# A change to a kernel

A Trainium2 kernel in Tile for eight cores. Each change is traced through the code before it is run; then its result is given, and at the end why.

## The inputs

From the reference program:

~~~python
kernel_name = 'mk_flamingo_gated_d1_seqx_r8_e5e71d'
~~~

The reference program's inputs, by name, type and shape, before any split over the cores:

~~~text
x: bfloat16 [32, 128, 128]
ctx_2048: bfloat16 [32, 128, 256]
mask_BxS2_fk1: bfloat16 [32, 128]
g_xattn: bfloat16 [1]
g_ffn: bfloat16 [1]
L0_xattn_W_src: bfloat16 [256, 256]
L0_xattn_b_src: bfloat16 [256]
L0_xattn_W_tgt: bfloat16 [128, 128]
L0_xattn_b_tgt: bfloat16 [128]
L0_xattn_W_out: bfloat16 [128, 256]
L0_xattn_b_out: bfloat16 [128]
L0_ffn_router_w: bfloat16 [8, 128]
L0_ffn_w1: bfloat16 [8, 128, 512]
L0_ffn_w2: bfloat16 [8, 512, 128]
~~~

## The kernel

This version passes the check below.

~~~python
import concourse.bass as bass
from concourse import mybir
from concourse.libnrt import (
    TRN2_NUM_CORES_PER_NODE,
    PhysicalAddress,
    get_dma_mask_from_physical,
    logical_to_physical_core_id,
)
BF = mybir.dt.bfloat16
F32 = mybir.dt.float32
I32 = mybir.dt.int32
AF = mybir.ActivationFunctionType
OP = mybir.AluOpType
AX = mybir.AxisListType
ALL = ("core_a", "core_b", "hbm")
NEG = -30000.0
NB = 4
def input_shard_spec():
    return {
        "x": (ALL, None, None),
        "ctx_2048": (ALL, None, None),
        "mask_BxS2_fk1": (ALL, None),
    }
def kernel(tc, ins, outs):
    nc = tc.nc
    out = outs[0][:, :, :]
    ins = {k: (v[:] if len(v.shape) == 1 else v[tuple(slice(None) for _ in v.shape)]) for k, v in ins.items()}
    with (
        tc.manual_schedule(),
        tc.sbuf_pool(name="const", bufs=1) as cp,
        tc.sbuf_pool(name="work", bufs=2) as wp,
        tc.tile_pool(name="land", bufs=1, space=bass.MemoryType.DRAM) as lp,
    ):
        body(tc, nc, out, ins, cp, wp, lp)
def body(tc, nc, out, ins, cp, wp, lp):
    mm = nc.tensor.matmul
    tr = nc.tensor.transpose
    def mt(dst, src):
        mm(dst, src, ident[:], start=True, stop=True)
    pools = {"l": lp}
    def s1(dt=F32):
        return pools["a"].tile([128, 512 if dt == F32 else 1024], dt, name="s1", bufs=4)
    def sm(dt=F32):
        return pools["b"].tile([128, 512 if dt == F32 else 1024], dt, name="sm", bufs=4)
    def big():
        return pools["c"].tile([128, 2, 2, 2, 128], F32, name="big", bufs=2)
    x_all = cp.tile([128, 2, 2, 128], BF, name="x_all")
    x_sb = [x_all[:, g] for g in range(2)]
    ctx_sb = cp.tile([128, NB, 256], BF, name="ctx_sb")
    ws_sb = cp.tile([128, 2, 256], BF, name="ws_sb")
    wt_sb = cp.tile([128, 128], BF, name="wt_sb")
    wo_sb = cp.tile([128, 256], BF, name="wo_sb")
    rowsK = cp.tile([128, 128], BF, name="rowsK")
    rowsB = cp.tile([128, 128], BF, name="rowsB")
    rowsT = cp.tile([128, 2], BF, name="rowsT")
    dum = cp.tile([128, 128], BF, name="dum")
    ident = cp.tile([128, 128], BF, name="ident")
    par = cp.tile([128, 2], F32, name="par")
    tmb = cp.tile([128, NB, 128], BF, name="tmb")
    tmq = cp.tile([128, 2, 2, 2, 128], BF, name="tmq")
    ones = cp.tile([128, 128], BF, name="ones")
    epsc = cp.tile([128, 1], F32, name="epsc")
    mhalf = cp.tile([128, 2], F32, name="mhalf")
    w1_sb = [cp.tile([128, 2, 512], BF, name=f"w1_{i}") for i in range(4)]
    w2_sb = [cp.tile([128, 2, 4, 128], BF, name=f"w2_{i}") for i in range(4)]
    wsb = cp.tile([128, 512], BF, name="wsb")
    wtT = cp.tile([128, 128], BF, name="wtT")
    cT = cp.tile([128, 2, NB, 128], BF, name="cT")
    colK = cp.tile([128, 3], F32, name="colK")
    mbias = cp.tile([128, NB], F32, name="mbias")
    KT = cp.tile([128, NB, 128], BF, name="KT")
    V = cp.tile([128, NB, 8, 17], BF, name="V")
    xnT = [cp.tile([128, 256], BF, name=f"xnT{g}") for g in range(2)]
    QE = [cp.tile([128, 2, 2, 128], BF, name=f"QE{g}") for g in range(2)]
    rwT = cp.tile([128, 8], BF, name="rwT")
    gt = cp.tile([128, 2], F32, name="gt")
    rowsG = cp.tile([128, 128], BF, name="rowsG")
    woG = cp.tile([128, 256], BF, name="woG")
    x2nT = [cp.tile([128, 256], BF, name=f"x2nT{g}") for g in range(2)]
    acc = [cp.tile([128, 2, 128], F32, name=f"acc{g}") for g in range(2)]
    perm = cp.tile([128, 257], BF, name="perm")
    land = pools["l"].tile([2, 8, 128, 128], BF, name="land")
    odd = cp.tile([128, 2, 128], F32, name="odd")
    cw = [cp.tile([128, 2, 8], F32, name=f"cw{g}") for g in range(2)]
    bad = cp.tile([128, 32], BF, name="bad")
    rda = cp.tile([128, 32], F32, name="rda")
    mine = [cp.tile([128, 260], BF, name="mine0"), cp.tile([128, 256], BF, name="mine1")]
    every = [cp.tile([128, 8, 260], BF, name="every0")]
    unsafe = cp.tile([1, 1], I32, name="unsafe")
    nc.vector.memset(dum[:], 0.0)
    nc.vector.memset(rowsK[:], 0.0)
    nc.vector.memset(rowsB[:], 0.0)
    nc.vector.memset(rowsT[:], 0.0)
    nc.vector.memset(epsc[:], 1e-5)
    nc.vector.memset(mhalf[:], -0.5)
    nc.vector.memset(ones[:], 1.0)
    nc.sync.dma_start(
        out=x_all[:].rearrange("p g i d -> p g (i d)"),
        in_=ins["x"].rearrange("(g b) (q i) d -> (b q) g (i d)", g=2, i=2),
    )
    nc.sync.dma_start(out=ctx_sb[:], in_=ins["ctx_2048"].rearrange("b s f -> s b f"))
    nc.scalar.preload_act_table_set("natural_log_exp_and_others")
    nc.sync.dma_start(out=ws_sb[:], in_=ins["L0_xattn_W_src"].rearrange("(k o) f -> o k f", o=128))
    nc.sync.dma_start(out=wt_sb[:], in_=ins["L0_xattn_W_tgt"])
    nc.sync.dma_start(
        out=tmb[:].rearrange("p b t -> p (b t)"),
        in_=ins["mask_BxS2_fk1"].rearrange("b t -> (b t)").unsqueeze(0).broadcast_to([128, NB * 128]),
    )
    nc.sync.dma_start(out=rowsK[0:2, :], in_=ins["L0_xattn_b_src"].rearrange("(k p) -> k p", p=128))
    nc.sync.dma_start(out=rowsK[2:3, :], in_=ins["L0_xattn_b_tgt"].unsqueeze(0))
    nc.sync.dma_start(out=rowsT[0:1, 0:1], in_=ins["g_xattn"].unsqueeze(0))
    nc.sync.dma_start(out=rowsT[0:1, 1:2], in_=ins["g_ffn"].unsqueeze(0))
    nc.sync.dma_start(out=wo_sb[:], in_=ins["L0_xattn_W_out"])
    nc.sync.dma_start(out=rowsB[0:1, :], in_=ins["L0_xattn_b_out"].unsqueeze(0))
    nc.sync.dma_start(out=rowsB[1:9, :], in_=ins["L0_ffn_router_w"])
    for i in range(4):
        es = slice(2 * i, 2 * i + 2)
        nc.sync.dma_start(out=w1_sb[i][:], in_=ins["L0_ffn_w1"][es].rearrange("e d h -> d e h"))
        nc.sync.dma_start(out=w2_sb[i][:], in_=ins["L0_ffn_w2"][es].rearrange("e (p c) d -> p e c d", c=4))
    nc.gpsimd.memset(ident[:], 0.0)
    nc.gpsimd.affine_select(
        out=ident[:], in_=ident[:], compare_op=OP.not_equal, fill=1.0, base=0,
        pattern=[[-1, 128]], channel_multiplier=1,
    )
    nc.vector.tensor_reduce(par[:, 0:1], ident[:].rearrange("p (i k d) -> p k i d", k=2, d=16)[:, 0], axis=AX.XY, op=OP.add)
    nc.gpsimd.tensor_scalar(par[:, 1:2], par[:, 0:1], -0.25, 0.25, op0=OP.mult, op1=OP.add)
    nc.gpsimd.tensor_scalar_mul(par[:, 0:1], par[:, 0:1], 0.25)
    nc.gpsimd.memset(perm[:], 0.0)
    nc.gpsimd.affine_select(
        out=perm[:], in_=perm[:], compare_op=OP.not_equal, fill=1.0, base=1,
        pattern=[[-1, 257]], channel_multiplier=2,
    )
    nc.gpsimd.memset(V[:, :, :, 16], 1.0)
    nc.gpsimd.memset(mine[0][:], 0.0)
    def parity_mask(g, k, eng):
        eng.tensor_scalar_mul(
            tmq[:, g, k].rearrange("p i t -> p (i t)"),
            tmb[:, 2 * g:2 * g + 2].rearrange("p i t -> p (i t)"), par[:, k:k + 1],
        )
    parity_mask(0, 1, nc.gpsimd)
    def filler(n, t, w=512):
        for _ in range(n):
            mm(
                t[:, 0:w], dum[:], dum[:].unsqueeze(1).broadcast_to([128, w // 128, 128]),
                start=True, stop=True,
            )
    def stats(src0, src1, mv):
        sts = [wp.tile([128, 6], F32, name="st", bufs=4) for _ in range(2)]
        for st, src in zip(sts, (src0, src1)):
            nc.vector.bn_stats(st[:], src)
        for i in range(2):
            nc.vector.bn_aggr(mv[:, i, :], sts[i][:])
    def rstd_ln(mv):
        ln = wp.tile([128, 2], F32, name="ln")
        nc.scalar.activation(ln[:], mv[:, :, 1], AF.Ln, bias=epsc[:])
        return ln
    def rstd_act(mv):
        return rstd_exp(rstd_ln(mv))
    def rstd_exp(ln):
        rs = wp.tile([128, 2], F32, name="rs")
        nc.scalar.activation(rs[:], ln[:], AF.Exp, scale=-0.5)
        return rs
    def rstd_pool(mv):
        ve = wp.tile([128, 2], F32, name="ve")
        nc.vector.tensor_scalar_add(ve[:], mv[:, :, 1], 1e-5)
        rs = wp.tile([128, 2], F32, name="rs")
        nc.gpsimd.tensor_tensor(rs[:], ve[:], mhalf[:], op=OP.pow)
        return rs
    def ln1_half(g, xn, i, eng):
        eng.tensor_scalar(
            xn[:, i, :], x_sb[g][:, i, :], mvs[g][:, i, 0:1], rss[g][:, i:i + 1], op0=OP.subtract, op1=OP.mult
        )
    def ln1(g, eng):
        xn = wp.tile([128, 2, 128], BF, name="xn")
        for i in range(2):
            ln1_half(g, xn, i, eng)
        return xn
    def ln1_T(g, xn, px):
        for i in range(2):
            mt(px[:, i * 128:(i + 1) * 128], xn[:, i, :])
    def ln1_copy(g, px, copy):
        copy(
            xnT[g][:].rearrange("d (p i) -> d i p", i=2), px[:, 0:256].rearrange("d (i p) -> d i p", i=2)
        )
    def tok(g, i):
        return slice(i, None, 2) if g == 0 else slice(i * 128, i * 128 + 128)
    def q_proj(g):
        pq = sm()
        mm(pq[:, 0:256], wtT[:], xnT[g][:], start=True, stop=True)
        return pq
    def q_evac(g, pq, i):
        nc.vector.scalar_tensor_tensor(
            QE[g][:, :, i, :], pq.unsqueeze(1).broadcast_to([128, 2, 128]), colK[:, 2:3],
            tmq[:, g, :, i, :], op0=OP.add, op1=OP.mult,
        )
    def wsT(j, k):
        o = (k * 2 + j) * 128
        return wsb[:, o:o + 128]
    phase_b = tc.psum_pool(name="psb", bufs=4)
    pools["b"] = phase_b.__enter__()
    phase_a = tc.psum_pool(name="psa", bufs=4)
    pools["a"] = phase_a.__enter__()
    pd = s1()
    filler(6, pd)
    mvs = [wp.tile([128, 2, 2], F32, name=f"mv_{g}") for g in range(2)]
    rss = [None, None]
    stats(x_sb[0][:, 0, :], x_sb[0][:, 1, :], mvs[0])
    rss[0] = rstd_act(mvs[0])
    stats(x_sb[1][:, 0, :], x_sb[1][:, 1, :], mvs[1])
    filler(1, pd, 256)
    xn0 = ln1(0, nc.vector)
    def ctx_T(g, pc, js=range(2)):
        for j in js:
            for i in range(2):
                o = (j * 2 + i) * 128
                mm(
                    pc[:, o:o + 128], ctx_sb[:, 2 * g + i, j * 128:(j + 1) * 128], ident[:], start=True, stop=True
                )
        return pc
    def ctx_copy(g, pc):
        nc.scalar.copy(cT[:, :, 2 * g:2 * g + 2, :], pc[:].rearrange("p (j b s) -> p j b s", j=2, b=2))
    def k_proj(g, pk):
        for j in range(2):
            mm(
                pk[:, 0:256], wsT(j, 0), cT[:, j, 2 * g:2 * g + 2].rearrange("p b s -> p (b s)"),
                start=(j == 0), stop=(j == 1),
            )
    def k_evac(g, pk):
        nc.scalar.activation(
            KT[:, 2 * g:2 * g + 2, :].rearrange("p b s -> p (b s)"), pk[:, 0:256], AF.Identity, bias=colK[:, 0:1]
        )
    pcA = s1()
    ctx_T(0, pcA)
    ctx_copy(0, pcA)
    px0 = sm()
    pt = sm(BF)
    pw = sm()
    for j in range(2):
        mm(pw[:, j * 128:j * 128 + 128], ws_sb[:, 0, j * 128:(j + 1) * 128], ident[:], start=True, stop=True)
    nc.scalar.copy(wsb[:, 0:256], pw[:, 0:256])
    rss[1] = rstd_act(mvs[1])
    pcB = sm()
    ctx_T(1, pcB, (0,))
    tr(pt[:, 0:128], wt_sb[:], ident[:])
    nc.vector.tensor_copy(wtT[:], pt[:, 0:128])
    parity_mask(0, 0, nc.vector)
    ln1_T(0, xn0, px0)
    for b in range(2):
        nc.vector.tensor_copy(
            xnT[0][:, b * 128:b * 128 + 128].rearrange("d (p i) -> d i p", i=2),
            px0[:, 0:256].rearrange("d (i b p) -> d b i p", i=2, b=2)[:, b],
        )
    xn1 = wp.tile([128, 2, 128], BF, name="xn")
    ln1_half(1, xn1, 0, nc.gpsimd)
    parity_mask(1, 1, nc.gpsimd)
    parity_mask(1, 0, nc.gpsimd)
    pcol = s1()
    mm(pcol[:, 0:3], rowsK[:], ident[:, 0:3], start=True, stop=True)
    for b in range(NB):
        mm(pcol[:, 3 + b:4 + b], tmb[:, b, :], ident[:, 0:1], start=True, stop=True)
    nc.vector.tensor_copy(colK[:], pcol[:, 0:3])
    nc.vector.tensor_scalar(mbias[:], pcol[:, 3:3 + NB], 0.0, NEG, op0=OP.is_equal, op1=OP.mult)
    ctx_T(1, pcB, (1,))
    pkA = [s1(), pd]
    pqA = []
    for b in range(2):
        for j in range(2):
            mm(pkA[b][:, 0:128], wsT(j, 0), cT[:, j, b, :], start=(j == 0), stop=(j == 1))
        nc.scalar.activation(KT[:, b, :], pkA[b][:, 0:128], AF.Identity, bias=colK[:, 0:1])
        pqA.append(sm())
        mm(pqA[b][:, 0:128], wtT[:], xnT[0][:, b * 128:b * 128 + 128], start=True, stop=True)
    mm(pcol[:, 8:10], ident[:, 0:1].broadcast_to([128, 128]), rowsT[:], start=True, stop=True)
    nc.scalar.activation(gt[:], pcol[:, 8:10], AF.Exp, scale=2.0)
    ctx_copy(1, pcB)
    pw2 = sm(BF)
    for j in range(2):
        tr(pw2[:, j * 128:j * 128 + 128], ws_sb[:, 1, j * 128:(j + 1) * 128], ident[:])
    q_evac(0, pqA[0][:, 0:128], 0)
    q_evac(0, pqA[1][:, 0:128], 1)
    phase_a.__exit__(None, None, None)
    phase_c = tc.psum_pool(name="psc", bufs=2, reuse_waits="tile")
    pools["c"] = phase_c.__enter__()
    def row_tiles(b, half):
        for i in range(2):
            r = slice(64 * half + 32 * i, 64 * half + 32 * i + 32)
            yield i, KT[r, b, :], QE[b // 2][r, :, b % 2, :], r
    def half_probs(b, half, P, nmT=None, selr=None):
        ST = big()
        for i, k_, q_, _ in row_tiles(b, half):
            mm(ST[:, i, 0], k_, q_, start=True, stop=nmT is None)
        if nmT is not None:
            for i in range(2):
                for k in range(2):
                    mm(ST[:, i, 0, k, :], selr[:, 4 * half + 2 * i + k, :], nmT[:], start=False, stop=(k == 1))
        nc.scalar.activation(
            P[:, 4 * half:4 * half + 4, :].rearrange("s (i k) t -> s i k t", k=2), ST[:, :, 0], AF.Exp,
            bias=mbias[:, b:b + 1],
        )
    def ptile():
        return wp.tile([128, 8, 128], BF, name="P", bufs=3)
    def weighted(b, P, pu):
        o = (b % 2) * 136
        for h in range(8):
            mm(pu[:, o + h * 17:o + h * 17 + 17], P[:, h, :], V[:, b, h, :], start=True, stop=True)
    def normalise(b, pu):
        o = (b % 2) * 136
        u3 = pu[:, o:o + 136].rearrange("p (h d) -> p h d", d=17)
        rd = rda[:, b * 8:b * 8 + 8]
        nc.vector.reciprocal(rd, u3[:, :, 16])
        un = wp.tile([128, 8, 16], BF, name="un")
        nc.vector.tensor_tensor(
            un[:], u3[:, :, 0:16], rd.unsqueeze(2).broadcast_to([128, 8, 16]), op=OP.mult
        )
        return un
    def guard():
        cl = wp.tile([128, 32], F32, name="cl")
        nc.vector.tensor_scalar(cl[:], rda[:], 1e30, 1e-30, op0=OP.min, op1=OP.max)
        nc.vector.tensor_tensor(bad[:], cl[:], rda[:], op=OP.not_equal)
    def u_evac(b, pt, uT):
        r = slice((b % 2) * 128, (b % 2) * 128 + 128)
        nc.vector.tensor_scalar_add(uT[:, r], pt[:, r], colK[:, 1:2])
    def u_T(b, un, pt, uT):
        i = b % 2
        mt(pt[:, i * 128:(i + 1) * 128], un[:].rearrange("p h d -> p (h d)"))
        u_evac(b, pt, uT)
    def resid_x(g, pa):
        mm(
            pa[:, 0:256], ident[:, 0:1].broadcast_to([128, 128]),
            rowsG[:].unsqueeze(1).broadcast_to([128, 2, 128]), start=True, stop=False,
        )
        if g == 0:
            mm(pa[:, 0:256], ident[:], x_sb[g].rearrange("p i d -> p (i d)"), start=False, stop=False)
        else:
            for b in range(2):
                for i in range(2):
                    o = 128 * b + 1 - i
                    mm(
                        pa[:, b * 128:b * 128 + 128], perm[:, o:o + 128], x_sb[g][:, i, :],
                        start=False, stop=False,
                    )
    def resid_n(g, pa):
        for i in range(2):
            mm(pa[:, i * 128:i * 128 + 128], xnT[g][:, tok(g, i)], woG[:, 0:128], start=False, stop=False)
    def project(g, pa, uT):
        for i in range(2):
            r = slice(i * 128, i * 128 + 128)
            mm(pa[:, r], uT[:, tok(g, i)], woG[:, 128:256], start=False, stop=(i == 1))
    def ln2_stats(g, pa):
        mv = wp.tile([128, 2, 2], F32, name="mv2")
        stats(pa[:, 0:128], pa[:, 128:256], mv)
        return mv
    def copy_acc(g, pa):
        nc.vector.tensor_copy(acc[g][:].rearrange("p i d -> p (i d)"), pa[:, 0:256])
    def ln2_norm(g, pa, mv, rs, eng=nc.vector):
        x2n = wp.tile([128, 2, 128], BF, name="x2n")
        for i in range(2):
            (eng if i else nc.vector).tensor_scalar(
                x2n[:, i, :], pa[:, i * 128:i * 128 + 128], mv[:, i, 0:1], rs[:, i:i + 1],
                op0=OP.subtract, op1=OP.mult,
            )
        return x2n
    def x2_T(g, x2n, pt2):
        for i in range(2):
            tr(pt2[:, i * 128:(i + 1) * 128], x2n[:, i, :], ident[:])
        nc.vector.tensor_copy(x2nT[g][:], pt2[:, 0:256])
    def x2_mt(i, x2n, pt2):
        r = slice(i * 128, (i + 1) * 128)
        mt(pt2[:, r], x2n[:])
        nc.vector.tensor_copy(x2nT[0][:, r], pt2[:, r])
    def logits(g):
        pl = sm()
        for i in range(2):
            mm(pl[:, i * 8:i * 8 + 8], x2nT[g][:, i * 128:i * 128 + 128], rwT[:], start=True, stop=True)
        return pl
    def router(g, pl):
        lg = pl[:, 0:16].rearrange("p (b e) -> p b e", e=8)
        m8 = wp.tile([128, 2, 8], F32, name="m8")
        dl = wp.tile([128, 2, 8], F32, name="dl")
        mr = wp.tile([128, 2, 8], F32, name="mr")
        for i in range(2):
            nc.vector.max(m8[:, i, :], lg[:, i, :])
        nc.vector.tensor_tensor(dl[:], lg, m8[:, :, 0:1].broadcast_to([128, 2, 8]), op=OP.subtract)
        th = wp.tile([128, 2, 8], F32, name="th")
        nc.scalar.activation(th[:], dl[:], AF.Tanh, scale=0.5)
        nc.gpsimd.memset(m8[:, :, 2:8], 3.0e38)
        yield
        for i in range(2):
            nc.vector.match_replace(mr[:, i, :], m8[:, i, :], lg[:, i, :], -3.0e38)
        yield
        den = wp.tile([128, 2, 8], F32, name="den")
        nc.vector.tensor_scalar(den[:], th[:], -1.0, 1.0, op0=OP.mult, op1=OP.add)
        sel = wp.tile([128, 2, 8], F32, name="sel")
        nc.vector.tensor_tensor(sel[:], mr[:], lg, op=OP.not_equal)
        nc.vector.reciprocal(den[:], den[:])
        ex = wp.tile([128, 2, 2, 8], F32, name="ex")
        yield
        nc.vector.scalar_tensor_tensor(ex[:, 0], th[:], 1.0, den[:], op0=OP.add, op1=OP.mult)
        yield
        nc.vector.tensor_tensor(ex[:, 1], ex[:, 0], sel[:], op=OP.mult)
        yield
        s1_ = wp.tile([128, 4], F32, name="s1")
        nc.vector.tensor_reduce(s1_[:], ex[:].rearrange("p k i e -> p (k i) e"), axis=AX.X, op=OP.add)
        yield
        s2 = wp.tile([128, 2], F32, name="s2")
        nc.vector.scalar_tensor_tensor(s2[:], s1_[:, 0:2], 1e-9, s1_[:, 2:4], op0=OP.mult, op1=OP.add)
        yield
        nc.vector.reciprocal(s2[:], s2[:])
        yield
        nc.vector.scalar_tensor_tensor(
            cw[g][:], ex[:, 1], gt[:, 1:2], s2[:].unsqueeze(2).broadcast_to([128, 2, 8]), op0=OP.mult, op1=OP.mult
        )
    def hb():
        return pools["d"].tile([128, 512], F32, name="hb", bufs=4)
    def mm1(g, e, hps=None):
        hs = []
        for k in range(2):
            hp = hps[k] if hps else hb()
            for c in range(2):
                mm(
                    hp[:, c * 256:c * 256 + 256], w1_sb[e // 2][:, e % 2, 2 * k + c::4], x2nT[g][:],
                    start=True, stop=True,
                )
            h = wp.tile([128, 2, 256], BF, name="hs", bufs=8)
            nc.scalar.activation(h[:].rearrange("p c t -> p (c t)"), hp[:], AF.Gelu)
            hs.append(h)
        return hs
    def mm2(g, e, hs):
        yp = sm()
        for i in range(2):
            for c in range(4):
                mm(
                    yp[:, i * 128:i * 128 + 128], hs[c // 2][:, c % 2, i * 128:i * 128 + 128],
                    w2_sb[e // 2][:, e % 2, c, :], start=(c == 0), stop=(c == 3),
                )
        return yp
    def combine_half(g, i, e, y):
        dst = mine[g][:, i * 128:i * 128 + 128] if e == 7 else acc[g][:, i, :]
        nc.vector.scalar_tensor_tensor(dst, y, cw[g][:, i, e:e + 1], acc[g][:, i, :], op0=OP.mult, op1=OP.add)
    def combine_two(g, i, e, y, merge):
        o = odd[:, i, :]
        if e % 2 == 0 or e > merge:
            combine_half(g, i, e, y)
        elif e == 1:
            nc.vector.tensor_scalar_mul(o, y, cw[g][:, i, e:e + 1])
        else:
            nc.vector.scalar_tensor_tensor(o, y, cw[g][:, i, e:e + 1], o, op0=OP.mult, op1=OP.add)
        if e == merge:
            dst = mine[g][:, i * 128:i * 128 + 128] if e == 7 else acc[g][:, i, :]
            nc.vector.tensor_tensor(dst, acc[g][:, i, :], o, op=OP.add)
    def combine(g, e, yp):
        for i in range(2):
            combine_half(g, i, e, yp[:, i * 128:i * 128 + 128])
    def mm1_half(g, i, e, parts=1):
        hps = [hb() for _ in range(parts)]
        h = wp.tile([128, 2, 256], BF, name="hs", bufs=8)
        h = h[:].rearrange("p c t -> p (c t)")
        w = 512 // parts
        for c in range(4):
            k, o = divmod(c * 128, w)
            mm(
                hps[k][:, o:o + 128], w1_sb[e // 2][:, e % 2, c::4], x2nT[g][:, i * 128:i * 128 + 128],
                start=True, stop=True,
            )
            if o + 128 == w:
                nc.scalar.activation(h[:, k * w:k * w + w], hps[k][:, 0:w], AF.Gelu)
        return h
    def mm2_half(g, i, e, h):
        yp = sm()
        for c in range(4):
            mm(
                yp[:, 0:128], h[:, c * 128:c * 128 + 128], w2_sb[e // 2][:, e % 2, c, :],
                start=(c == 0), stop=(c == 3),
            )
        return yp[:, 0:128]
    out_v = out.rearrange("(r g b) t d -> g b r t d", g=2, b=2)
    def send(g, dst, **kw):
        with tc.collective(replica_groups=[list(range(8))], shared_outs=[dst[:]], sems=1, **kw) as cc:
            (recv,) = cc.sems
            inc = cc.remote_dma_broadcast_einops(dst[:], mine[g][:], remote_sem=recv, repeat="R p f -> S p R f")
            cc.wait_inc(recv, inc, acquire=[dst[:]])
    def send_root(g, dst):
        with tc.collective(replica_groups=[list(range(8))], shared_outs=[dst[:]], sems=2) as cc:
            for arm in tc.SwitchCoreId([mybir.EngineType.Pool, mybir.EngineType.SP], n=2 * TRN2_NUM_CORES_PER_NODE):
                rank = arm.logical % 8
                phys = [
                    logical_to_physical_core_id(arm.logical - rank + r, arm.node_id_4, trn_type="TRN2")
                    for r in range(8)
                ]
                masks = [get_dma_mask_from_physical(phys[r], phys[0]) for r in range(8)]
                if rank == 0:
                    cc.wait_entry_barrier(synchronizes=[dst[:]])
                    for i in range(2):
                        cc.wait_inc(cc.sems[i], sum(bin(m).count("1") for m in masks[1:]), acquire=[dst[i]])
                        nc.sync.dma_start(
                            out=out_v[g, i, 1:8].rearrange("r (a t) d -> a r (t d)", a=16),
                            in_=dst[i, 1:8].rearrange("r (a t) d -> a r (t d)", a=16),
                        )
                        if i == 0:
                            nc.sync.dma_start(
                                out=out_v[g, :, 0].rearrange("b t d -> t b d"),
                                in_=mine[g][:].rearrange("t (b d) -> t b d", b=2),
                            )
                else:
                    pa = PhysicalAddress.from_phys(phys[0], node_id=arm.node_id_4)
                    for i in range(2):
                        r = slice(i * 128, i * 128 + 128)
                        cc.remote_dma(
                            dst[i, rank], mine[g][:, r], remote_sem=cc.sems[i], pid=pa.pnc,
                            routing_id=pa.rid, dma_engine_mask=masks[rank],
                        )
    def store(g, src):
        if g == 0:
            nc.sync.dma_start(
                out=out.rearrange("(r g b) (q i) d -> g (b q) r (i d)", g=2, b=2, i=2)[0], in_=src[:, :, 0:256]
            )
        else:
            for i in range(2):
                nc.sync.dma_start(
                    out=out_v[1, i].rearrange("r t d -> t r d"), in_=src[:, :, i * 128:i * 128 + 128]
                )
    P = [None] * NB
    def v_mm(g):
        pv = sm()
        for i in range(2):
            for j in range(2):
                mm(
                    pv[:, i * 128:(i + 1) * 128], cT[:, j, 2 * g + i, :], wsT(j, 1), start=(j == 0), stop=(j == 1)
                )
        return pv
    def v_evac(g, pv):
        nc.vector.tensor_copy(
            V[:, 2 * g:2 * g + 2, :, 0:16], pv[:, 0:256].rearrange("p (b h d) -> p b h d", b=2, h=8)
        )
    P[0] = ptile()
    half_probs(0, 0, P[0])
    half_probs(0, 1, P[0])
    nc.vector.tensor_scalar_add(gt[:], gt[:], 1.0)
    ln1_half(1, xn1, 1, nc.vector)
    nc.vector.reciprocal(gt[:], gt[:])
    nc.vector.tensor_copy(wsb[:, 256:512], pw2[:, 0:256])
    nc.vector.tensor_scalar(gt[:], gt[:], -2.0, 1.0, op0=OP.mult, op1=OP.add)
    px1 = sm()
    filler(1, px1)
    ln1_T(1, xn1, px1)
    pkB = sm()
    k_proj(1, pkB)
    ln1_copy(1, px1, nc.vector.tensor_copy)
    nc.vector.tensor_scalar_add(
        KT[:, 2:4, :].rearrange("p b s -> p (b s)"), pkB[:, 0:256], colK[:, 0:1]
    )
    pv0 = v_mm(0)
    v_evac(0, pv0)
    P[1] = ptile()
    half_probs(1, 0, P[1])
    pq1 = q_proj(1)
    q_evac(1, pq1[:, 0:128], 0)
    half_probs(1, 1, P[1])
    q_evac(1, pq1[:, 128:256], 1)
    nc.gpsimd.tensor_scalar_mul(rowsG[:], rowsB[:], gt[:, 0:1])
    pwo = sm()
    for j in range(2):
        mt(pwo[:, j * 128:128 + j * 128], wo_sb[:, j * 128:(j + 1) * 128])
    mt(pwo[:, 256:384], rowsB[:])
    puA = sm()
    weighted(0, P[0], puA)
    un0 = normalise(0, puA)
    P[2] = ptile()
    half_probs(2, 0, P[2])
    nc.scalar.activation(woG[:], pwo[:, 0:256], AF.Copy, scale=gt[:, 0:1])
    puA1 = sm()
    filler(1, puA1)
    weighted(1, P[1], puA1)
    half_probs(2, 1, P[2])
    un1 = normalise(1, puA1)
    nc.vector.tensor_copy(rwT[:], pwo[:, 257:265])
    mt(puA[:, 272:400], un0[:].rearrange("p h d -> p (h d)"))
    uTA = wp.tile([128, 256], BF, name="uT")
    nc.vector.tensor_scalar_add(uTA[:, 0:128], puA[:, 272:400], colK[:, 1:2])
    paA = sm()
    resid_x(0, paA)
    mt(puA1[:, 272:400], un1[:].rearrange("p h d -> p (h d)"))
    P[3] = ptile()
    half_probs(3, 0, P[3])
    nc.vector.tensor_scalar_add(uTA[:, 128:256], puA1[:, 272:400], colK[:, 1:2])
    resid_n(0, paA)
    project(0, paA, uTA)
    half_probs(3, 1, P[3])
    pv1 = v_mm(1)
    puB = sm()
    phase_c.__exit__(None, None, None)
    phase_d = tc.psum_pool(name="psd", bufs=4, reuse_waits="tile")
    pools["d"] = phase_d.__enter__()
    hp0 = [hb(), hb()]
    hp0f = hp0[0]
    filler(3, hp0f)
    mvA = ln2_stats(0, paA)
    rsA = rstd_act(mvA)
    nc.scalar.preload_act_table_set("gelu_and_others")
    v_evac(1, pv1)
    nc.vector.tensor_copy(acc[0][:, 1, :], paA[:, 128:256])
    weighted(2, P[2], puB)
    weighted(3, P[3], puB)
    x2nA = [wp.tile([128, 128], BF, name=f"x2nA{i}", bufs=1) for i in range(2)]
    for i, src in ((1, acc[0][:, 1, :]), (0, paA[:, 0:128])):
        nc.vector.tensor_scalar(
            x2nA[i][:], src, mvA[:, i, 0:1], rsA[:, i:i + 1], op0=OP.subtract, op1=OP.mult
        )
    uTB = wp.tile([128, 256], BF, name="uT")
    paB = sm()
    x2_mt(1, x2nA[1], hp0[1])
    x2_mt(0, x2nA[0], hp0[0])
    resid_x(1, paB)
    nc.scalar.copy(acc[0][:, 0, :], paA[:, 0:128])
    un2 = normalise(2, puB)
    un3 = normalise(3, puB)
    hs = {(0, 0): mm1(0, 0, hp0)}
    plA = logits(0)
    rA = router(0, plA)
    next(rA)
    hs[(0, 1)] = mm1(0, 1)
    for i, un in enumerate((un2, un3)):
        mt(puB[:, i * 128:i * 128 + 128], un[:].rearrange("p h d -> p (h d)"))
    resid_n(1, paB)
    next(rA)
    nc.vector.tensor_scalar_add(uTB[:], puB[:, 0:256], colK[:, 1:2])
    hs[(0, 2)] = mm1(0, 2)
    ypA = [mm2(0, 0, hs.pop((0, 0)))]
    next(rA)
    next(rA)
    project(1, paB, uTB)
    hs[(0, 3)] = mm1(0, 3)
    next(rA)
    copy_acc(1, paB)
    accB = acc[1][:].rearrange("p i d -> p (i d)")
    mvB = wp.tile([128, 2, 2], F32, name="mv2")
    stB = [wp.tile([128, 6], F32, name="st", bufs=4) for _ in range(2)]
    ypA.append(mm2(0, 1, hs.pop((0, 1))))
    next(rA)
    nc.vector.bn_stats(stB[0][:], accB[:, 0:128])
    next(rA)
    nc.vector.bn_stats(stB[1][:], accB[:, 128:256])
    next(rA)
    nc.vector.bn_aggr(mvB[:, 0, :], stB[0][:])
    next(rA, None)
    nc.vector.bn_aggr(mvB[:, 1, :], stB[1][:])
    rsB = rstd_pool(mvB)
    combine(0, 0, ypA[0])
    combine(0, 1, ypA[1])
    for n in range(2, 8):
        yp = mm2(0, n, hs.pop((0, n)))
        if n == 5:
            plB = logits(1)
        if n < 6:
            hs[(0, n + 2)] = mm1(0, n + 2)
        else:
            for k in (2 * n - 12, 2 * n - 11):
                hs[k] = mm1_half(1, 0, k)
        if n == 2:
            x2nB = ln2_norm(1, accB, mvB, rsB, nc.gpsimd)
        if n == 4:
            pt2B = sm(BF)
            x2_T(1, x2nB, pt2B)
        if n == 5:
            rB = router(1, plB)
            next(rB)
        combine(0, n, yp)
        if n == 5:
            next(rB)
        if n == 6:
            for _ in rB:
                pass
            guard()
            nc.vector.tensor_reduce(mine[0][:, 258:259], bad[:], axis=AX.X, op=OP.max)
        if n == 7:
            send(0, every[0])
            store(0, every[0])
    ahead = 4
    for n in range(16):
        yp = mm2_half(1, n // 8, n % 8, hs.pop(n))
        while ahead < min(16, n + 5):
            hs[ahead] = mm1_half(1, ahead // 8, ahead % 8, parts=1 + ahead // 15)
            ahead += 1
        combine_two(1, n // 8, n % 8, yp, 7 if n // 8 else 4)
        if n == 9:
            fl = wp.tile([128, 8], BF, name="fl")
            nc.gpsimd.tensor_copy(fl[:], every[0][:, :, 258])
        if n == 10:
            pf = sm()
            mm(pf[:, 0:8], ones[:], fl[:], start=True, stop=True)
            nbad = cp.tile([1, 1], F32, name="nbad")
            nc.vector.tensor_reduce(nbad[:], pf[0:1, 0:8], axis=AX.X, op=OP.add)
            nc.gpsimd.tensor_copy(unsafe[:], nbad[:])
    send_root(1, land)
    phase_d.__exit__(None, None, None)
    phase_b.__exit__(None, None, None)
    def safe_attention():
        mb2 = wp.tile([128, 4 * 128], BF, name="mb2", bufs=1)
        nc.vector.tensor_scalar(mb2[:], tmb[:].rearrange('p b t -> p (b t)'), 0.0, NEG, op0=OP.is_equal, op1=OP.mult)
        selr = wp.tile([128, 8, 128], BF, name="selr", bufs=1)
        nc.gpsimd.memset(selr[:], 1.0)
        nc.gpsimd.affine_select(
            out=selr[:], in_=selr[:], compare_op=OP.is_equal, fill=0.0, base=0,
            pattern=[[-1, 8], [0, 128]], channel_multiplier=1,
        )
        for g in range(2):
            pu = sm()
            pt = sm()
            uT = wp.tile([128, 256], BF, name="uT")
            for b in (2 * g, 2 * g + 1):
                Sm = wp.tile([128, 8, 128], F32, name="Sm", bufs=1)
                for half in range(2):
                    S = big()
                    for i, k_, _, r in row_tiles(b, half):
                        for k in range(2):
                            mm(S[:, i, 0, k, :], QE[g][r, k, b % 2, :], k_, start=True, stop=True)
                    nc.vector.tensor_tensor(
                        Sm[:, 4 * half:4 * half + 4, :].rearrange("t (i k) s -> t i k s", k=2), S[:, :, 0],
                        mb2[:, b * 128:(b + 1) * 128].unsqueeze(1).unsqueeze(1).broadcast_to([128, 2, 2, 128]),
                        op=OP.add,
                    )
                nm = wp.tile([128, 128], BF, name="nm", bufs=1)
                nc.vector.memset(nm[:], 0.0)
                nc.vector.tensor_reduce(nm[:, 0:8], Sm[:], axis=AX.X, op=OP.max, negate=True)
                pn = sm(BF)
                tr(pn[:, 0:128], nm[:], ident[:])
                nmT = wp.tile([128, 128], BF, name="nmT")
                nc.vector.tensor_copy(nmT[:], pn[:, 0:128])
                P = ptile()
                for half in range(2):
                    half_probs(b, half, P, nmT, selr)
                weighted(b, P, pu)
                un = normalise(b, pu)
                u_T(b, un, pt, uT)
            pa = sm()
            resid_x(g, pa)
            resid_n(g, pa)
            project(g, pa, uT)
            copy_acc(g, pa)
            mv = ln2_stats(g, acc[g][:].rearrange("p i d -> p (i d)"))
            rs = rstd_pool(mv)
            x2n = ln2_norm(g, acc[g][:].rearrange("p i d -> p (i d)"), mv, rs)
            pt2 = sm()
            for i in range(2):
                mm(pt2[:, i * 128:(i + 1) * 128], x2n[:, i, :], ident[:], start=True, stop=True)
            nc.vector.tensor_copy(x2nT[g][:], pt2[:, 0:256])
    every_s = [cp.tile([128, 8, 260 if g == 0 else 256], BF, name=f"every_s{g}") for g in range(2)]
    flag = nc.values_load(unsafe[0:1, 0:1], min_val=0, max_val=1024)
    with tc.If(flag > 0, preferred_fallthrough_block=False):
        with tc.psum_pool(name="psb2", bufs=2) as pools["b"]:
            with tc.psum_pool(name="psc2", bufs=2) as pools["c"]:
                safe_attention()
            with tc.psum_pool(name="psd2", bufs=4) as pools["d"]:
                for g in range(2):
                    for _ in router(g, logits(g)):
                        pass
                    for e in range(8):
                        combine(g, e, mm2(g, e, mm1(g, e)))
                    send(g, every_s[g], stream="safe")
                    store(g, every_s[g])
~~~

## The check

Each version is built for the chip and then run in the instruction-level simulator with its race detector on. The run must end, and the outputs must be finite and agree with the reference within bounds. A version can fail by a data race, a semaphore race, a deadlock, NaN or inf, wrong values, a read of memory that it has not written, or a refusal by the build. The simulator fills memory that was never written with NaN and refuses most reads of bytes that still belong to an earlier tile. Tile gives a tile its slot at its first write; tiles of one tag take their slots in the order in which the code first writes them, while other ready work may be reordered; a deadlock over slots is found when the kernel is built. The race detector takes semaphore waits and drains, with what follows from them, as order. Queue order serves between TensorE's matmuls and transposes, except in the row-tile case below; on another engine it does not order a compute instruction's write after an earlier compute instruction's read, whatever the distance. It also counts as data races, when nothing orders them, two engines on one PSUM bank and 32-partition quadrant, reads included; two matmuls from different row tiles of one tiling mode into one bank and quadrant; and two Pool instructions in which different Q7 cores both read or both write the same 16 partitions, the cores being counted from each operand's start partition. A wait on an engine's compute instruction covers its earlier compute instructions. Most reads of SBUF or PSUM bytes last written under another tensor's name are refused, padding included.

## Change 1, to the kernel above

~~~diff
--- before.py
+++ after.py
@@ -314,8 +314,8 @@
         return un
     def guard():
         cl = wp.tile([128, 32], F32, name="cl")
-        nc.vector.tensor_scalar(cl[:], rda[:], 1e30, 1e-30, op0=OP.min, op1=OP.max)
-        nc.vector.tensor_tensor(bad[:], cl[:], rda[:], op=OP.not_equal)
+        nc.gpsimd.tensor_scalar(cl[:], rda[:], 1e30, 1e-30, op0=OP.min, op1=OP.max)
+        nc.gpsimd.tensor_tensor(bad[:], cl[:], rda[:], op=OP.not_equal)
     def u_evac(b, pt, uT):
         r = slice((b % 2) * 128, (b % 2) * 128 + 128)
         nc.vector.tensor_scalar_add(uT[:, r], pt[:, r], colK[:, 1:2])
@@ -657,6 +657,7 @@
                 hs[k] = mm1_half(1, 0, k)
         if n == 2:
             x2nB = ln2_norm(1, accB, mvB, rsB, nc.gpsimd)
+            guard()
         if n == 4:
             pt2B = sm(BF)
             x2_T(1, x2nB, pt2B)
@@ -664,14 +665,16 @@
             rB = router(1, plB)
             next(rB)
         combine(0, n, yp)
+        if n == 6:
+            nc.vector.tensor_reduce(mine[0][:, 258:259], bad[:], axis=AX.X, op=OP.max)
         if n == 5:
             next(rB)
         if n == 6:
+            for _ in range(3):
+                next(rB)
+        if n == 7:
             for _ in rB:
                 pass
-            guard()
-            nc.vector.tensor_reduce(mine[0][:, 258:259], bad[:], axis=AX.X, op=OP.max)
-        if n == 7:
             send(0, every[0])
             store(0, every[0])
     ahead = 4
~~~

### Trace

1. The diff, hunk by hunk.
- In `guard()`, both instructions move from `nc.vector` to `nc.gpsimd`. They touch `rda` [128, 32] F32, `cl` [128, 32] F32 (work pool, tag "cl", 2 buffers) and `bad` [128, 32] BF.
- At `n == 2`, `guard()` is added after `ln2_norm(1, ...)`.
- After `combine(0, n, yp)`, the `tensor_reduce` of `bad` into `mine[0][:, 258:259]` is placed under `n == 6`, ahead of the router steps.
- At `n == 6`, the full drain of `rB` and the old `guard()` go; three `next(rB)` come instead.
- At `n == 7`, the drain of `rB` runs before `send` and `store`.

2. Are the new operands legal for the engine? `rda`, `cl` and `bad` come from `cp` and `wp`, both `tc.sbuf_pool`, so no PSUM operand reaches GpSimd, which the Trainium skill's PSUM page forbids. The kernel already runs a two-op `nc.gpsimd.tensor_scalar` (mult, add) and a `nc.gpsimd.tensor_tensor` (pow). The new ops are min, max and not_equal on F32 inputs with a BF output of 0 or 1. The Trainium skill does not say which of these ALU ops Pool takes. No printed line refuses them, so a small doubt remains here.

3. Is all of `rda` written before the moved read? `normalise(b)` writes `rda[:, b*8:b*8+8]`: b=0 gives 0:8, b=1 8:16, b=2 16:24, b=3 24:32. The calls for `un0` and `un1` come in phase c; `un2` and `un3` come before `mm1(0, 0, hp0)`. All four precede the `n` loop, so at n=2 the 32 columns are complete. The writes are on VectorE and the read on Pool; Tile tracks that as a dependency and emits a wait.

4. Pool neighbours at n=2: the second half of `ln2_norm` (`x2n[:, 1, :]`), then `cl`, then `bad`; the next Pool work is the `m8` memset of `rB` at n=5. Could different Q7 cores touch the same 16 partitions? Every operand starts at partition 0 and spans 128, so core k keeps partitions 16k to 16k+15 throughout. The write of `cl` followed by its read is an ordinary tracked read after write. No collision comes from this.

5. Does anything overwrite `rda`, `cl` or `bad` too early? `guard()` is called once, so tag "cl" holds one tile in two buffers and `bad` has one writer. `rda` is written again only by `normalise` in `safe_attention`, on VectorE inside `tc.If`. The old guard read on VectorE and the new one reads on Pool, so the write after read now crosses engines. The `If` depends on `unsafe`: made on Pool by `nc.gpsimd.tensor_copy(unsafe[:], nbad[:])`, long after `bad`, and loaded by `values_load`. A wait on that Pool instruction covers the earlier Pool reads, and Tile also tracks the access itself.

6. The reduce at n=6 reads `bad` on VectorE, written on Pool at n=2, and is tracked across engines. It writes column 258 of `mine[0]`; `combine(0, 7)` writes columns 0:256; `memset(mine[0][:], 0.0)` came long before. All precede `send(0, every[0])` at n=7, so the flag column travels complete, and `fl` reads column 258 on arrival.

7. Count the yields of `router`: after the `m8` memset (1), `match_replace` (2), `ex` allocation (3), `ex[:, 0]` (4), `ex[:, 1]` (5), `s1_` (6), `s2` (7), reciprocal (8), then the `cw[g]` write and the end. n=5 takes two steps. n=6 takes steps 3, 4 and 5. The n=7 loop takes 6, 7 and 8 and finishes with `cw[1]`. No `next` without a default passes the end, so no StopIteration arises.

8. Is `cw[1]` late? Its first reader is `combine_two(1, 0, 0, ...)` in the 16-trip loop after n=7, so it is written first. The calls `mm1_half(1, 0, k)` at n=6 and 7 read `x2nT[1]` and weights only.

9. Does the delay hold a PSUM slot? The last read of `plB` is `sel` in step 3, which still runs at n=6. Tag "sm" runs yp4, pt2B, yp5, plB, yp6, yp7, then the half tiles; plB's slot is freed at n=6. No cycle appears. The router tags "m8" to "s2" have two buffers for `rA` and `rB`, and `rA` ended before the loop.

10. Weighing: values are unchanged, since the same min, max and compare run on the same data. The riskiest new access is Pool's read of `rda` at n=2, closed by the `normalise(3, puB)` write traced ahead of the loop. What remains is the unstated Pool support for `not_equal`. The forecast is a pass.

Verdict before the run: it passes the check (chance of passing: 87 in 100).

### Result

The version was refused by the build.

~~~text
AssertionError: tensor_tensor on nc.gpsimd: not_equal with in0 dt.float32, in1 dt.float32 and out dt.bfloat16 has no Pool-engine datapath: with a floating-point out the Pool engine runs only pow, or add, subtract and mult on floating-point inputs (neuron-cc: NCC_IBIR766 "the Pool engine only supports pow/add/subtract/mult for float TensorTensor", or NCC_IXCG966 / NCC_IXCG083 when in0 is a 32- or 64-bit integer); use nc.vector.tensor_tensor
~~~

## Trying a fix

The message refuses a `tensor_tensor` on `nc.gpsimd` with `not_equal`, both inputs float32 and the output bfloat16. That is the second line of `guard()`: `cl` and `rda` are F32, `bad` is BF. With a floating-point output Pool runs only pow, or add, subtract and mult on floating-point inputs. The change set this off by moving the comparison from `nc.vector` to `nc.gpsimd`; steps 2 and 10 left it as a doubt. The clamp before it is a `tensor_scalar` and was emitted first without a refusal. One repair is to supply an engine that compares these two float tensors, and the message names VectorE. Only the comparison goes back; the clamp stays on Pool, and the early call and spread router steps stay. The router's `not_equal` is already on `nc.vector`, so no other line needs mending.

~~~diff
--- before.py
+++ after.py
@@ -316,5 +316,5 @@
         cl = wp.tile([128, 32], F32, name="cl")
         nc.gpsimd.tensor_scalar(cl[:], rda[:], 1e30, 1e-30, op0=OP.min, op1=OP.max)
-        nc.gpsimd.tensor_tensor(bad[:], cl[:], rda[:], op=OP.not_equal)
+        nc.vector.tensor_tensor(bad[:], cl[:], rda[:], op=OP.not_equal)
     def u_evac(b, pt, uT):
         r = slice((b % 2) * 128, (b % 2) * 128 + 128)
~~~

The comparison returns to the engine and form that the passing kernel used, so this refusal goes. VectorE now waits at `n == 2` for Pool's `cl`, which needs only `rda` and earlier Pool work fed by instructions already issued, so no cycle forms. The reduce at `n == 6` reads `bad` on the engine that wrote it, with Tile tracking the dependency. No tile or slot is added. A fault later in the build could still have been hidden, but steps 7 and 9 hold. Chance of passing: 92 in 100.

The patched version passed the check.

The run confirms that the comparison was the only refused line: the clamp with min and max built and passed on Pool, as did the early `guard()` call and the spread router steps. The patched version was not run on a chip. The patch cures the fault. It gives up the move of one instruction, since the comparison runs on VectorE after waiting for Pool's `cl`.

## Why change 1 failed

The deciding rule comes from the build: what Pool may run depends on the instruction form, the ALU op and the dtypes together, and a two-tensor comparison with a floating-point output is outside its set. The assertion stops the build, so no wait, schedule or value comes into play. Before the change the comparison was protected by standing on `nc.vector`.

On a chip. The build refuses this version, so no program exists and nothing reaches a chip.

The trace in hindsight. Step 2 went wrong. It stopped at the right place and then let the step end on "No printed line refuses them". It leaned on the kernel's own `nc.gpsimd.tensor_tensor(rs[:], ve[:], mhalf[:], op=OP.pow)`, but that shows legality for pow only; it says nothing of a comparison. Step 10 kept this as a remaining doubt and still forecast a pass at 87, although no printed line supported it. The min and max of the Pool `tensor_scalar` had no printed support either, and step 10 dropped them from the doubt; the patched version keeps them on Pool and passed.

The printed code held a hint: its only Pool `tensor_tensor` before the change uses pow, while the two-tensor `OP.not_equal` in `router`, which makes `sel`, is on `nc.vector`. The `OP.not_equal` on `nc.gpsimd` belongs to `affine_select`, another instruction. These hints do not state the rule, which the message supplies.

The yield count of step 7, eight yields with steps 3 to 5 at n = 6, recounts correctly.

To carry over. When an instruction moves from VectorE to Pool, check the exact combination of instruction form, ALU op and dtypes: a float-output `tensor_tensor` on Pool takes pow, or add, subtract and mult on floating-point inputs, so a two-tensor comparison such as `not_equal` with a float output must stay on VectorE.
